# A change to a kernel

A Trainium2 kernel in raw Bass for eight cores. Each change is traced through the code before it is run; then its result is given, and at the end why.

## The inputs

The reference program's inputs, by name, type and shape, before any split over the cores:

~~~text
L0_attn_x: float32 [4, 2048, 256]
L0_attn_mask: bool [512, 512]
L0_attn_Wq: float32 [256, 256]
L0_attn_bq: float32 [256]
L0_attn_Wk: float32 [256, 256]
L0_attn_bk: float32 [256]
L0_attn_Wv: float32 [256, 256]
L0_attn_bv: float32 [256]
L0_attn_Wo: float32 [256, 256]
L0_attn_bo: float32 [256]
L0_ffn_w_gate: float32 [704, 256]
L0_ffn_w_up: float32 [704, 256]
L0_ffn_w_down: float32 [256, 704]
L0_c: float32 [4, 256]
L0_wmod: float32 [256, 1536]
~~~

## The kernel

This version passes the check below. Parts that the changes do not touch are left out, as marked.

~~~python
from contextlib import ExitStack
import concourse.bass as bass
from concourse import mybir
ALU = mybir.AluOpType
ACT = mybir.ActivationFunctionType
F32 = mybir.dt.float32
F32R = mybir.dt.float32r
AX_X = mybir.AxisListType.X
CORES = 8
P = 128
D = 256
COLUMNS = 17
DC = D // P
HEADS, DH = 16, 16
HPC = HEADS // DC
RG = 4
RW = P // RG
SETS = HEADS // RG
VE = DH + 1
FF = 704
FC = (FF + P - 1) // P
FL = FF - (FC - 1) * P
BLK = 16
SEQ = 2048
PAST = SEQ // 2 // P
OWN = SEQ // 2 // P
TILES = PAST + OWN
GT = 4
GW = GT * P
GROUPS = TILES // GT
# ... lines 31 to 34 left out
ROUND_K = float(2 ** 22 - 4)
# ... lines 36 to 39 left out
FFN_SLOT = TILES
# ... lines 41 to 45 left out
    for k, slot in zip(range(FC, UNITS), slots):
        table[slot] = table.get(slot, []) + [k]
ABS_IN = dict(ROUND_IN)
# ... lines 49 to 55 stand in the diff
def blocks(ap):
    return ap.rearrange("p (n b) -> p n b", b=BLK)
def per_block(ap, n):
    return ap.unsqueeze(2).broadcast_to([ap.shape[0], n, BLK])
def is_own(t):
    return PAST <= t < TILES
NO_JOBS = [[], [], [], []]
def front_jobs(s):
# ... lines 64 to 66 left out
    jobs = [[], [], ["xT0", "xT1"], []], [["q0"], [], ["q1", "k0"], ["k1"]], [["v0"], [], ["v1", "kt0"], ["kt1"]]
    if g < PAST // GT:
        return g, jobs[0] if s % GT == 2 else NO_JOBS
    return g, {1: jobs[0], 2: jobs[1] if g * GT >= PAST else NO_JOBS, 3: jobs[2] if g * GT >= PAST else NO_JOBS}.get(s % GT, NO_JOBS)
# ... lines 71 to 77 stand in the diff
        g, front = front_jobs(s)
        front = [[("front", g, j) for j in place] for place in front]
        jobs += front[0] + ([("mT", s - 2)] if is_own(s - 2) else []) + front[1] + front[2]
        jobs += ([("y", s - 2)] if is_own(s - 2) else []) + front[3]
        jobs += late.get(s, []) + [("weights",) + j for j in WEIGHT_JOBS_IN.get(s, [])]
# ... lines 83 to 91 left out
def adaln_block(nc, x_first, x_own, columns, kv_bias, rows_in, wqkvT, woT_in, w_gate, w_up, w_down, wmod, out):
# ... lines 93 to 95 left out
    with ExitStack() as ctx:
        prep = ExitStack()
        def sb(name, shape, dtype=F32, stack=ctx):
            return stack.enter_context(nc.sbuf_tensor(name, shape, dtype))
        def sem(name):
            return ctx.enter_context(nc.semaphore(name))
# ... lines 102 to 106 left out
        ident = sb("ident", [P, P])
# ... lines 108 to 114 left out
        flag, parity, headmask, bqk, cT = (small[:, lo:hi] for lo, hi in ((0, 1), (1, 3), (3, 11), (11, 15), (15, 17)))
        bqk1, bqkn = sb("bqk1", [P, 4]), sb("bqkn", [P, 4])
        mod_f = sb("mod_f", [P, 4])
        causal = sb("causal", [P, P])
# ... lines 119 to 129 left out
        vext = sb("vext", [P, 2, GT, HEADS, VE])
        sT = sb("sT", [P, 2, HEADS, P])
        state = sb("state", [P, 2, SETS, RG, RW])
        numT_sb = sb("numT_sb", [P, SETS, P])
        den, rden = sb("den", [P, HEADS]), sb("rden", [P, HEADS])
# ... lines 135 to 139 left out
        raw_gu = sb("raw_gu", [P, 2 * FC, D], stack=prep)
        raw_d = sb("raw_d", [P, DC, FF], stack=prep)
        wmod_sb = sb("wmod_sb", [P, DC, 6 * D], stack=prep)
        wo_raw = sb("wo_raw", [P, DC, D], stack=prep)
        siluT = sb("siluT", [P, DC], stack=prep)
        silu_rep = sb("silu_rep", [P, DC, P], stack=prep)
        brow = sb("brow", [2, 2 * D], stack=prep)
        ones, onesR = sb("ones", [2, P], stack=prep), sb("onesR", [2, P], F32R, prep)
# ... lines 148 to 154 stand in the diff
        gsign, gabs = sb("gsign", [P, D], stack=prep), sb("gabs", [P, D], stack=prep)
        amax, sclr, rcp, nsc = (sb(n, [P, UNITS, 2 * D // BLK], stack=prep) for n in ("amax", "sclr", "rcp", "nsc"))
        prep.close()
# ... lines 158 to 166 left out
        banks = ctx.enter_context(nc.psum_tensor("banks", [P, 8, 512], F32))
        score = banks[:, 0:4].rearrange("p b (h n) -> p b h n", n=P)
        numT = banks[:, 4, :].rearrange("p (j n) -> p j n", j=SETS)
        numer = banks[:, 4, :].rearrange("p (h e) -> p h e", e=RW)
        state_sum = banks[:, 5, 0:HEADS * VE].rearrange("p (c h e) -> p c h e", c=DC, e=VE)
        gu_ps = [banks[:, 3 * p:3 * p + 3].rearrange("p b n -> p (b n)") for p in range(2)]
        xT_ps = [banks[:, 3 * p, 0:D].rearrange("p (c n) -> p c n", c=DC) for p in range(2)]
        hTb_ps = [banks[:, 3 * p + 1, 0:(FC - FA) * P] for p in range(2)]
        hTa_ps, y_ps = banks[:, 6, 0:FA * P], banks[:, 7, 0:D]
        qa_ps = banks[:, 4, :]
        ha_ps = [gu_ps[p][:, 1024 - FA * P:1024 - FA * P + FF] for p in range(2)]
        in_x = [sem(f"in_x{g}") for g in range(GROUPS)]
        in_small, in_bias, in_rows, in_kv, in_q, in_wo, in_d = (
# ... lines 180 to 186 stand in the diff
        W = {n: sem("w_" + n) for n in names}
        names = """bn_ready stats_ready ve_ready rstd_ready nmr_ready xn_ready xT_ready hT_ready
            kvproj_ready vpast_ready kpast_ready qk_ready negative_ready exp_ready phi_ready q_one_ready
# ... lines 190 to 192 left out
        S = {n: sem("att_" + n) for n in names}
# ... lines 194 to 203 left out
        def weight_parts(job):
# ... lines 205 to 209 left out
            _, m, kc, part = job
# ... lines 211 to 216 left out
        def work(*job):
            return banks[:, BANK[job], :]
# ... lines 219 to 229 left out
        def _(sp):
# ... lines 231 to 239 left out
            sp.dma_start(wmod_sb[:, :, 0:2 * D], wmod[:, 0:2 * D].rearrange("(j p) d -> p j d", p=P)).then_inc(in_mod[0], 16)
# ... lines 241 to 245 left out
            sp.dma_start(wmod_sb[:, :, 2 * D:6 * D], wmod[:, 2 * D:6 * D].rearrange("(j p) d -> p j d", p=P)).then_inc(in_mod[1], 16)
# ... lines 247 to 252 left out
                sp.wait_ge(F["out"], T + 1)
                sp.dma_start(out_tiles[:, T, :], X[:, T, :]).then_inc(stored, 16)
            sp.wait_ge(stored, 16 * OWN)
# ... lines 256 to 261 stand in the diff
                nc.gpsimd.memset(ident[:], 0.0).then_inc(W["consts"], 1)
                nc.gpsimd.memset(causal[:], 1.0).then_inc(W["consts"], 1)
                nc.gpsimd.memset(mhalf[:], -0.5).then_inc(W["consts"], 1)
                nc.gpsimd.memset(ones[:], 1.0).then_inc(W["consts"], 1)
                nc.gpsimd.memset(minus_one[:], -1.0).then_inc(W["consts"], 1)
                nc.gpsimd.memset(state[:].rearrange("p a j r e -> p (a j r e)"), 0.0).then_inc(S["padded"], 1)
                pool.wait_ge(W["consts"], 5)
                nc.gpsimd.affine_select(out=ident[:], in_=ident[:], compare_op=ALU.not_equal, fill=1.0,
                                        base=0, pattern=[[-1, P]], channel_multiplier=1).then_inc(W["consts"], 1)
                nc.gpsimd.affine_select(out=causal[:], in_=causal[:], compare_op=ALU.is_ge, fill=0.0,
                                        base=0, pattern=[[1, P]], channel_multiplier=-1).then_inc(W["consts"], 1)
# ... lines 273 to 287 stand in the diff
            def fp4_divide(k):
                n = width[k] // BLK
                pool.wait_ge(W["rcp_ready"], k + 1)
                after(pool, W["q_ready"], k - 1)
                nc.gpsimd.tensor_tensor(blocks(qv[:, k % 2, 0:width[k]]), blocks(units[k]),
                                        per_block(rcp[:, k, 0:n], n), ALU.mult).then_inc(W["v_ready"], 1)
            def fp4_scale(k):
                n = width[k] // BLK
                pool.wait_ge(W["absmax_ready"], k + 1)
                nc.gpsimd.tensor_scalar(nsc[:, k, 0:n], amax[:, k, 0:n], -SIX, -TINY, ALU.mult, ALU.min).then_inc(W["nsc_ready"], 1)
                if k >= FC:
                    r = (k - FC) % DC
                    pool.wait_ge(W["gain_ready"], 1)
                    pool.wait_ge(W["nsc_ready"], 2 * k - FC + 1)
                    nc.gpsimd.tensor_tensor(nsc[:, k, 0:n], nsc[:, k, 0:n], gains[:, r:r + 1].broadcast_to([P, n]),
                                            ALU.mult).then_inc(W["nsc_ready"], 1)
                pool.wait_ge(W["nsc_ready"], k + 1 + max(0, k + 1 - FC))
                pool.wait_ge(W["q_ready"], k + 1)
                nc.gpsimd.tensor_tensor(blocks(units[k]), blocks(qa[:, k % 2, 0:width[k]]),
                                        per_block(nsc[:, k, 0:n], n), ALU.mult).then_inc(W["wq_ready"], 1)
            def weights_low(job):
                n = WEIGHT_JOBS.index(job)
                kc, lo, w = weight_parts(job)[1]
                pool.wait_ge(W["weightsH_ready"], n + 1)
                nc.gpsimd.tensor_tensor(guL[:, kc, lo:lo + w], gu_whole[:, lo % FF:lo % FF + w], guH[:, kc, lo:lo + w],
# ... lines 313 to 324 stand in the diff
                pool.wait_ge(W["gabo_step"], 3)
                nc.gpsimd.tensor_tensor(woT[:], wo_raw[:], ga_row[:].unsqueeze(1).broadcast_to([P, DC, D]),
                                        ALU.mult).then_inc(W["wo_ready"], 1)
                nc.gpsimd.tensor_tensor(gabo[:], bo_row, ga_row[:], ALU.mult).then_inc(W["gabo_ready"], 1)
            def attention(s):
                if is_own(s):
                    u = s - PAST
                    b = sT[:, u % 2, HPC:HEADS]
                    pool.wait_ge(S["copyB_ready"], u + 1)
                    nc.gpsimd.affine_select(out=b, in_=b, compare_op=ALU.is_ge, fill=0.0, base=0,
# ... lines 335 to 339 left out
            def feed_forward(T):
                def there(ahead):
                    return 0 <= T + ahead < OWN
                if there(2):
                    x, t = T % 2, (T + 2) % 4
                    nc.gpsimd.tensor_scalar(xnsc[:, t, :], xmax[:, t, :], -SIX, -TINY, ALU.mult, ALU.min).then_inc(F["xnsc"], 1)
# ... lines 346 to 348 left out
                    nc.gpsimd.tensor_tensor(blocks(xq[:, x, :]), blocks(xa[:, x, :]), per_block(xnsc[:, t, :], NX),
                                            ALU.mult).then_inc(F["xq"], 1)
                if there(3):
# ... lines 352 to 354 left out
                    nc.gpsimd.tensor_tensor(blocks(xv[:, w, :]), blocks(h2[:, u, :]), per_block(xr[:, u, :], NX),
                                            ALU.mult).then_inc(F["xv"], 1)
                if there(-1):
# ... lines 358 to 360 left out
                    nc.gpsimd.tensor_scalar(hnsc[:, t, :], hmax[:, t, :], -SIX, -TINY, ALU.mult, ALU.min).then_inc(F["hnsc"], 1)
                    pool.wait_ge(F["hnsc"], T)
                    for n, (lo, hi) in enumerate(pieces(T - 1)):
                        pool.wait_ge(F["hqn"], made(T - 1, n))
                        nc.gpsimd.tensor_tensor(blocks(ha[:, p, lo:hi]), blocks(ha[:, p, lo:hi]),
                                                per_block(hnsc[:, t, lo // BLK:hi // BLK], (hi - lo) // BLK),
                                                ALU.mult).then_inc(F["hq"], 1)
                if there(4):
                    x = T % 2
                    pool.wait_ge(F["xn"], T + 5)
                    nc.gpsimd.tensor_tensor(xc[:, x, :], f_xn[:, x, :], cb_row[:], ALU.mult).then_inc(F["xc"], 1)
                    pool.wait_ge(F["xc"], T + 5)
                    nc.gpsimd.tensor_tensor(h2[:, T % 4, :], xc[:, x, :], sb_row[:], ALU.add).then_inc(F["h2"], 1)
                if there(0):
                    for n, (lo, hi) in enumerate(pieces(T)):
                        pool.wait_ge(F["hr"], made(T, n))
                        after(pool, F["hs"], made(T - 2))
                        nc.gpsimd.tensor_tensor(blocks(hv[:, T % 2, lo:hi]), blocks(h[:, T % 2, lo:hi]),
                                                per_block(hr[:, T % 4, lo // BLK:hi // BLK], (hi - lo) // BLK),
                                                ALU.mult).then_inc(F["hv"], 1)
# ... lines 381 to 387 stand in the diff
                    if job[0] == "gu":
                        weights_low(job)
# ... lines 390 to 392 left out
                    fp4_scale(k)
                for k in DIVIDE_IN.get(s, []):
# ... lines 395 to 401 stand in the diff
                if is_own(s - 1):
                    pool.wait_ge(S["xn_ready"], (s - 1) // GT * GT + GT)
                    pool.wait_ge(W["gabo_ready"], 1)
                    nc.gpsimd.tensor_tensor(x_of(s - 1), x_of(s - 1), gabo[:], ALU.add).then_inc(S["xg_ready"], 1)
# ... lines 406 to 414 left out
        def _(act):
            def loads():
                act.dma_start(small[:], columns).then_inc(in_small, 16)
                act.dma_start(brow[:], kv_bias).then_inc(in_bias, 16)
            def condition():
# ... lines 420 to 425 stand in the diff
                nc.scalar.activation(kvbH[:], brow[:], ACT.Copy)
                nc.scalar.activation(onesR[:], ones[:], ACT.Copy).then_inc(W["kvbH_ready"], 1)
            def exponential_ahead():
                act.wait_ge(W["consts"], 5)
                nc.scalar.activation(early[:], minus_one[:], ACT.Exp)
# ... lines 431 to 437 stand in the diff
                if n == 0:
                    nc.scalar.activation(ga_row[:], b[:, 0:D], ACT.Copy)
                    nc.scalar.activation(sb_row[:], b[:, D:2 * D], ACT.Copy).then_inc(W["rows_ready"], 1)
                else:
                    nc.scalar.activation(cb_row[:], b[:, 0:D], ACT.Copy, bias=1.0).then_inc(W["rows_ready"], 1)
            def fp4_abs(k):
# ... lines 444 to 450 left out
                nc.scalar.activation(a, qv[:, k % 2, 0:width[k]], ACT.Abs, scale=ROUND_K).then_inc(W["a_ready"], 1)
            def weights_high(job):
                n = WEIGHT_JOBS.index(job)
                b = work("weights", *job)
                act.wait_ge(W["weights_full"], n + 1)
                kind, parts = weight_parts(job)
                if kind == "gu":
                    kc, lo, w = parts
                    after(act, W["guL_ready"], last_of_part(n))
                    nc.scalar.activation(guH[:, kc, lo:lo + w], b[:, 0:w], ACT.Copy)
                    last = nc.scalar.activation(gu_whole[:, lo % FF:lo % FF + w], b[:, 0:w], ACT.Copy)
# ... lines 462 to 465 left out
            def norm(g):
# ... lines 467 to 469 left out
                for k in range(GT):
                    nc.scalar.activation(xn[:, k, :], x_of(GT * g + k), ACT.Identity, scale=rstd[:, g, k:k + 1],
                                         bias=nmr[:, g, k:k + 1]).then_inc(S["xn_ready"], 1)
            def modulate(g, ch):
                act.wait_ge(S["xT_ready"], 2 * g + ch + 1)
                if g == 0:
                    act.wait_ge(W["mod_ready"], 1)
                if g >= 2:
                    act.wait_ge(S["kvproj_ready"], GT * (g - 1))
                nc.scalar.activation(hT[:, g % 2, ch, :], work("front", g, f"xT{ch}"), ACT.Identity,
                                     scale=mod_f[:, 2 + ch:3 + ch], bias=mod_f[:, ch:ch + 1]).then_inc(S["hT_ready"], 1)
            def past_values(t):
# ... lines 482 to 486 left out
                nc.scalar.activation(vext[:, par, k, :, 0:DH], b[:, D:2 * D].rearrange("p (h e) -> p h e", e=DH), ACT.Identity,
                                     scale=flag).then_inc(S["vpast_ready"], 1)
            def negative(g, j):
                n = 4 * (g - PAST // GT)
                act.wait_ge(S["qk_ready"], n + j + 1)
                if n + j == 0:
                    act.wait_ge(W["bqk_ready"], 1)
                after(act, S["phi_ready"], n - 1 + j)
                nc.scalar.activation(ex[:, j % 2, :], work("front", g, QK[j]), ACT.Relu,
                                     scale=-1.0, bias=bqkn[:, j:j + 1]).then_inc(S["negative_ready"], 1)
            def exponential(g, j):
                act.wait_ge(S["negative_ready"], 4 * (g - PAST // GT) + j + 1)
                nc.scalar.activation(ex[:, j % 2, :], ex[:, j % 2, :], ACT.Exp, scale=-1.0).then_inc(S["exp_ready"], 1)
# ... lines 500 to 506 left out
            def keys(g, j):
                act.wait_ge(S["kt_ready"], 2 * (g - PAST // GT) + j + 1)
                nc.scalar.activation(ktok[:, g % 2, 2 * j:2 * j + 2, :],
                                     work("front", g, f"kt{j}").rearrange("p (t d) -> p t d", t=2),
                                     ACT.Copy).then_inc(S["ktok_ready"], 1)
            def attention(s):
# ... lines 513 to 522 left out
                if is_own(s):
                    u = s - PAST
                    act.wait_ge(S["score_ready"], u + 1)
                    nc.scalar.activation(sT[:, u % 2, HPC:HEADS].rearrange("p h n -> p (h n)"),
                                         banks[:, 2:4].rearrange("p b n -> p (b n)"), ACT.Copy).then_inc(S["copyB_ready"], 1)
                if "q0" in jobs:
                    exponential(g, 0)
                if is_own(s - 2):
                    u = s - 2 - PAST
                    act.wait_ge(S["mT_ready"], u + 1)
                    nc.scalar.activation(mergedT[:, u % 2].rearrange("p c n -> p (c n)"), work("mT", s - 2)[:, 0:D],
                                         ACT.Copy).then_inc(S["mergedT_ready"], 1)
                if is_own(s - 1):
# ... lines 536 to 538 left out
                    nc.scalar.activation(numT_sb[:], numT, ACT.Copy).then_inc(S["numTsb_ready"], 1)
# ... lines 540 to 549 left out
            def feed_forward(T):
                def there(ahead):
                    return 0 <= T + ahead < OWN
                if there(-2):
# ... lines 554 to 556 left out
                    nc.scalar.activation(hqTH[:, p, 0:FA, :].rearrange("p c n -> p (c n)"), hTa_ps, ACT.Copy).then_inc(F["hqTHa"], 1)
                    act.wait_ge(F["hTb"], T - 1)
                    nc.scalar.activation(hqTH[:, p, FA:FC, :].rearrange("p c n -> p (c n)"), b, ACT.Copy).then_inc(F["hqTHb"], 1)
                if there(2):
                    act.wait_ge(F["xv"], T + 3)
                    after(act, F["xq"], T + 1)
                    nc.scalar.activation(xa[:, T % 2, :], xv[:, T % 2, :], ACT.Abs, scale=ROUND_K).then_inc(F["xa"], 1)
                if there(-1):
                    for n, (lo, hi) in enumerate(pieces(T - 1)):
                        act.wait_ge(F["hv"], made(T - 1, n))
                        nc.scalar.activation(ha_ps[(T - 1) % 2][:, lo:hi], hv[:, (T - 1) % 2, lo:hi], ACT.Abs,
                                             scale=ROUND_K).then_inc(F["ha"], 1)
# ... lines 569 to 572 left out
                if there(1):
                    act.wait_ge(F["xT"], T + 2)
                    after(act, F["gu"], T)
                    nc.scalar.activation(xqTH[:, (T + 1) % 2], xT_ps[(T + 1) % 2], ACT.Copy).then_inc(F["xTH"], 1)
                if there(4):
                    act.wait_ge(S["nmr1_ready"], (T + 4) // 2 + 1)
                    after(act, F["xc"], T + 3)
                    nc.scalar.activation(f_xn[:, T % 2, :], X[:, T + 4, :], ACT.Identity, scale=rstd1[:, T + 4:T + 5],
                                         bias=nmr1[:, T + 4:T + 5]).then_inc(F["xn"], 1)
# ... lines 582 to 593 stand in the diff
                if s >= 0:
                    attention(s)
                for k in ABS_IN.get(s, []):
# ... lines 597 to 607 left out
        def _(pe):
            emptied = [None] * 8
            def take(bank, until):
# ... lines 611 to 613 left out
                return banks[:, bank, :]
# ... lines 615 to 620 left out
            def start_job(job):
                bank = BANK[job]
                if job[0] == "mod":
                    b = take(bank, (W["mod_ready"], 1))
                    pe.wait_ge(W["silu_ready"], 2)
                    pe.wait_ge(in_mod[0], 16)
                    mod_columns(b, range(4)).then_inc(W["mod_full"], 1)
                elif job[0] == "gain":
                    b = take(bank, (W["gain_copied"], 1))
                    pe.wait_ge(in_mod[1], 16)
                    mod_columns(b, (10, 11)).then_inc(W["gain_full"], 1)
                elif job[0] == "rows":
                    n = job[1]
                    b = take(bank, (W["rows_ready"], n + 1))
                    lo, w = ((2 * D, 2 * D), (4 * D, D))[n]
                    for kc in range(DC):
                        last = nc.tensor.matmul(b[:, 0:w], silu_rep[:, kc, :], wmod_sb[:, kc, lo:lo + w],
                                                start=(kc == 0), stop=(kc == DC - 1))
                    last.then_inc(W["rows_full"], 1)
            def weight_job(job):
                n = WEIGHT_JOBS.index(job[1:])
                b = take(BANK[job], (W["weightsH_ready"], n + 1) if n < GU_JOBS else (W["wdL_ready"], n - GU_JOBS + 1))
                if job[1] == "wd":
                    pe.wait_ge(W["wq_ready"], FC + DC if job[2] == 0 else UNITS)
                    for k in range(2):
                        f = 2 * job[2] + k
                        rows = P if f < FC - 1 else FL
                        for r in range(DC):
                            last = nc.tensor.transpose(b[0:rows, k * D + r * P:k * D + (r + 1) * P],
                                                       raw_d[:, r, f * P:f * P + rows], ident[:])
                else:
                    _, _, m, kc, part = job
                    for j in (range(4) if part == 0 else range(4, FC)):
                        rows = P if j < FC - 1 else FL
                        pe.wait_ge(W["wq_ready"], (FC * m + j) // 2 + 1)
                        col = (j - 4 * part) * P
                        last = nc.tensor.transpose(b[:, col:col + rows], raw_gu[0:rows, FC * m + j, kc * P:(kc + 1) * P],
                                                   ident[0:rows, 0:rows])
                last.then_inc(W["weights_full"], 1)
            def past_projection(t):
# ... lines 661 to 669 left out
                if t == 0:
                    pe.wait_ge(W["kvb_parts_ready"], 1)
                nc.tensor.matmul(b, onesR[:], kvb_parts[:], start=False, stop=True).then_inc(S["kvproj_ready"], 1)
            def front(g, job):
                bank, o = BANK[("front", g, job)], g - PAST // GT
                if job in ("xT0", "xT1"):
                    ch = int(job[2])
                    b = take(bank, (S["hT_ready"], 2 * g + (ch + 1 if g else DC)))
                    if g == 0:
                        pe.wait_ge(W["consts"], 7)
# ... lines 680 to 711 left out
            def scores(t):
                for ch in range(DC):
                    for r in range(RG):
                        rows = slice(32 * r, 32 * r + 32)
# ... lines 716 to 746 left out
            def add_state(t):
                par, k = (t // GT) % 2, t % GT
                if t < PAST:
                    pe.wait_ge(S["kpast_ready"], t + 1)
                    if t == 0:
                        pe.wait_ge(W["onecol_ready"], 1)
                elif k == 0:
                    pe.wait_ge(S["vext_ready"], 2 * (t // GT - PAST // GT) + 2)
                    pe.wait_ge(S["ktok_ready"], 2 * (t // GT - PAST // GT) + 2)
                for ch in range(DC):
                    last = nc.tensor.matmul(state_sum[:, ch].rearrange("p h e -> p (h e)"), ktok[:, par, k, ch * P:(ch + 1) * P],
                                            vext[:, par, k, HPC * ch:HPC * (ch + 1), :].rearrange("p h e -> p (h e)"),
                                            start=(t == 0 and ch == 0), stop=(t == TILES - 2 and ch == DC - 1), skip_group_check=True)
                last.then_inc(S["kv_ready"], 1)
            def attention(s):
# ... lines 762 to 775 left out
                if is_own(s - 2):
# ... lines 777 to 779 left out
                    for ch in range(DC):
                        last = nc.tensor.transpose(b[:, ch * P:(ch + 1) * P], merged[:, u2 % 2, ch * P:(ch + 1) * P], ident[:])
                    last.then_inc(S["mT_ready"], 1)
                if is_own(s - 1):
# ... lines 784 to 790 stand in the diff
                    pe.wait_ge(S["mergedT_ready"], u2 + 1)
                    if u2 == 0:
# ... lines 793 to 801 left out
            def feed_forward(T):
# ... lines 803 to 832 left out
                if there(-2):
# ... lines 834 to 839 left out
                    for n, (a, w, f) in enumerate(products):
                        rows = P if f < FC - 1 else FL
                        if f == FA and a is hqTH and w is wdH:
                            pe.wait_ge(F["hqTLb"], T - 1)
                        last = nc.tensor.matmul(y_ps, a[0:rows, p, f, :], w[0:rows, f, :],
                                                start=(n == 0), stop=(n == len(products) - 1))
                    last.then_inc(F["y"], 1)
                if there(-1):
# ... lines 848 to 854 left out
                    for f in range(FA):
                        last = nc.tensor.transpose(hTa_ps[:, f * P:(f + 1) * P], ha[:, p, f * P:(f + 1) * P], ident[:])
                    last.then_inc(F["hTa"], 1)
                    pe.wait_ge(F["hq"], made(T - 1))
# ... lines 859 to 868 stand in the diff
                    front(0, job[2])
                else:
                    start_job(job)
                keep_warm(KEEP_WARM.get(job[-1], 0))
            for s in range(0, LAST_SLOT):
                attention(s)
                for job in JOBS.get(s, []):
                    if job[0] in ("gain", "rows"):
# ... lines 877 to 879 left out
                if s == TILES:
# ... lines 881 to 884 left out
        def _(dve):
            def modulation():
                b = work("mod")
# ... lines 888 to 899 stand in the diff
                dve.wait_ge(step, first + 1)
                nc.vector.tensor_tensor(gabs[:, 0:w], gabs[:, 0:w], g, ALU.max).then_inc(step, 1)
                dve.wait_ge(step, first + 2)
                nc.vector.scalar_tensor_tensor(out=g, in0=gsign[:, 0:w], scalar=-1.0, in1=gabs[:, 0:w],
# ... lines 904 to 910 stand in the diff
                if k in (0, FC // 2):
                    dve.wait_ge(in_gu[k // (FC // 2)], 16 * 2)
                    dve.wait_ge(W["zeroed"], 2)
# ... lines 914 to 918 left out
                nc.vector.tensor_scalar(sclr[:, k, 0:n], amax[:, k, 0:n], SIX * TIE, TINY, ALU.mult, ALU.max).then_inc(W["scale_ready"], 1)
                dve.wait_ge(W["scale_ready"], k + 1)
                nc.vector.reciprocal(rcp[:, k, 0:n], sclr[:, k, 0:n]).then_inc(W["rcp_ready"], 1)
            def fp4_round(k):
# ... lines 923 to 926 left out
                nc.vector.scalar_tensor_tensor(out=qs[:, 0:w], in0=a, scalar=ROUND_C,
                                               in1=qv[:, k % 2, 0:w], op0=ALU.max, op1=ALU.add).then_inc(W["s_ready"], 1)
                dve.wait_ge(W["s_ready"], k + 1)
                after(dve, W["wq_ready"], k - 1)
                nc.vector.scalar_tensor_tensor(out=qa[:, k % 2, 0:w], in0=a, scalar=ROUND_C,
                                               in1=qs[:, 0:w], op0=ALU.max, op1=ALU.subtract).then_inc(W["q_ready"], 1)
# ... lines 933 to 939 left out
            def stats(g):
# ... lines 941 to 949 left out
                nc.vector.tensor_scalar(var_eps[:, g], mv[:, g, :, 1], LN_EPS, None, ALU.add).then_inc(S["ve_ready"], 1)
            def norm_shift(g):
                dve.wait_ge(S["rstd_ready"], g + 1)
                nc.vector.scalar_tensor_tensor(out=nmr[:, g], in0=mv[:, g, :, 0], scalar=-1.0, in1=rstd[:, g],
                                               op0=ALU.mult, op1=ALU.mult).then_inc(S["nmr_ready"], 1)
            def first_norm():
                dve.wait_ge(S["rstd_ready"], 1)
                for k in range(GT):
                    nc.vector.tensor_scalar(xn[:, k, :], x_of(k), mv[:, 0, k, 0:1], rstd[:, 0, k:k + 1], ALU.subtract,
                                            ALU.mult).then_inc(S["xn_ready"], 1)
            def first_modulate():
                dve.wait_ge(S["xT_ready"], 2)
                dve.wait_ge(W["mod_ready"], 1)
                nc.vector.tensor_scalar(hT[:, 0, 1, :], work("front", 0, "xT1"), mod_f[:, 3:4], mod_f[:, 1:2], ALU.mult,
                                        ALU.add).then_inc(S["hT_ready"], 1)
# ... lines 965 to 969 left out
            def phi(g, j):
# ... lines 971 to 974 left out
                nc.vector.scalar_tensor_tensor(out=phiT[:, g % 2, j, :], in0=work("front", g, QK[j]),
                                               scalar=bqk1[:, j:j + 1], in1=ex[:, j % 2, :],
                                               op0=ALU.add, op1=ALU.max).then_inc(S["phi_ready"], 1)
# ... lines 978 to 1050 left out
            def feed_forward(T):
                def there(ahead):
                    return 0 <= T + ahead < OWN
                if there(-3):
                    dve.wait_ge(F["y"], T - 2)
                    nc.vector.tensor_tensor(X[:, T - 3, :], y_ps, X[:, T - 3, :], ALU.add).then_inc(F["out"], 1)
                if there(-2):
                    p, b = T % 2, hTb_ps[T % 2]
                    dve.wait_ge(F["hqTHa"], T - 1)
                    nc.vector.tensor_tensor(hqTL[:, p, 0:FA, :].rearrange("p c n -> p (c n)"), hTa_ps,
                                            hqTH[:, p, 0:FA, :].rearrange("p c n -> p (c n)"), ALU.subtract).then_inc(F["hqTLa"], 1)
                    dve.wait_ge(F["hqTHb"], T - 1)
                    nc.vector.tensor_tensor(hqTL[:, p, FA:FC, :].rearrange("p c n -> p (c n)"), b,
                                            hqTH[:, p, FA:FC, :].rearrange("p c n -> p (c n)"), ALU.subtract).then_inc(F["hqTLb"], 1)
                x, u = T % 2, (T + 3) % 4
                if there(2):
                    dve.wait_ge(F["xa"], T + 3)
                    after(dve, F["xqn"], T + 2)
                    nc.vector.scalar_tensor_tensor(out=xs[:], in0=xa[:, x, :], scalar=ROUND_C, in1=xv[:, x, :],
                                                   op0=ALU.max, op1=ALU.add).then_inc(F["xs"], 1)
# ... lines 1071 to 1074 left out
                if there(2):
                    dve.wait_ge(F["xs"], T + 3)
                    nc.vector.scalar_tensor_tensor(out=xa[:, x, :], in0=xa[:, x, :], scalar=ROUND_C, in1=xs[:],
                                                   op0=ALU.max, op1=ALU.subtract).then_inc(F["xqn"], 1)
                if there(3):
                    dve.wait_ge(F["xmax"], T + 4)
                    nc.vector.tensor_scalar(xsc[:, u, :], xmax[:, u, :], SIX * TIE, TINY, ALU.mult, ALU.max).then_inc(F["xsc"], 1)
                parts = list(enumerate(pieces(T - 1))) if there(-1) else [(0, None)]
                for n, columns_ in parts:
                    if there(-1):
# ... lines 1085 to 1088 left out
                        nc.vector.scalar_tensor_tensor(out=hs[:, lo:hi], in0=ha_ps[p][:, lo:hi], scalar=ROUND_C, in1=hv[:, p, lo:hi],
                                                       op0=ALU.max, op1=ALU.add).then_inc(F["hs"], 1)
# ... lines 1091 to 1093 left out
                    if there(-1):
                        dve.wait_ge(F["hs"], made(T - 1, n))
                        nc.vector.scalar_tensor_tensor(out=ha[:, p, lo:hi], in0=ha_ps[p][:, lo:hi], scalar=ROUND_C, in1=hs[:, lo:hi],
                                                       op0=ALU.max, op1=ALU.subtract).then_inc(F["hqn"], 1)
                if there(0):
                    t = T % 4
                    for n, (lo, hi) in enumerate(pieces(T)):
                        m, of_blocks = made(T, n), slice(lo // BLK, hi // BLK)
                        dve.wait_ge(F["sg"], T + 1)
                        nc.vector.tensor_tensor(h[:, T % 2, lo:hi], h[:, T % 2, lo:hi], gu_ps[T % 2][:, FF + lo:FF + hi],
                                                ALU.mult).then_inc(F["h"], 1)
                        if there(1) and hi == FF:
                            dve.wait_ge(F["xTH"], T + 2)
                            nc.vector.tensor_tensor(xqTL[:, (T + 1) % 2], xT_ps[(T + 1) % 2], xqTH[:, (T + 1) % 2],
                                                    ALU.subtract).then_inc(F["xTL"], 1)
# ... lines 1109 to 1112 left out
                        nc.vector.tensor_scalar(hsc[:, t, of_blocks], hmax[:, t, of_blocks], SIX * TIE, TINY, ALU.mult,
# ... lines 1114 to 1116 left out
                elif there(1):
                    dve.wait_ge(F["xTH"], T + 2)
                    nc.vector.tensor_tensor(xqTL[:, (T + 1) % 2], xT_ps[(T + 1) % 2], xqTH[:, (T + 1) % 2],
                                            ALU.subtract).then_inc(F["xTL"], 1)
            def fp4_steps(s):
                for k in ROUND_IN.get(s, []):
# ... lines 1123 to 1131 stand in the diff
            for s in range(-1, LAST_SLOT):
                for job in WEIGHT_JOBS_IN.get(s - 1, []):
                    if job[0] == "wd":
# ... lines 1135 to 1172 left out
    for core in range(CORES):
# ... lines 1174 to 1184 left out
~~~

## The check

Each version is built for the chip and then run in the instruction-level simulator with its race detector on. The run must end, and the outputs must be finite and agree with the reference within bounds. A version can fail by a data race, a semaphore race, a deadlock, NaN or inf, wrong values, a read of memory that it has not written, or a refusal by the build. The simulator fills memory that was never written with NaN and refuses most reads of bytes that still belong to an earlier tile.

## Change 1, to the kernel above

~~~diff
--- before.py
+++ after.py
@@ -49,7 +49,7 @@
 WEIGHT_JOBS_IN = {4: [("gu", 0, 0, 0)], 5: [("gu", 0, 1, 0), ("gu", 0, 0, 1)], 6: [("gu", 0, 1, 1)], 7: [("gu", 1, 0, 0)],
                   8: [("gu", 1, 1, 0)], 9: [("gu", 1, 0, 1), ("gu", 1, 1, 1)], 11: [("wd", 0)], 13: [("wd", 1)], 14: [("wd", 2)]}
 STATS_IN, NORM_IN = {0: 2, 3: 3}, {0: 1, 3: 2, 6: 3}
-WARM_UP, KEEP_WARM = 16, {"mod": 2, "xT1": 3}
+WARM_UP, KEEP_WARM = 22, {"mod": 2, "xT1": 3}
 WEIGHT_JOBS = [job for s in sorted(WEIGHT_JOBS_IN) for job in WEIGHT_JOBS_IN[s]]
 GU_JOBS = sum(job[0] == "gu" for job in WEIGHT_JOBS)
 WD_JOBS = len(WEIGHT_JOBS) - GU_JOBS
@@ -71,7 +71,7 @@
 def work_banks():
     bank, turn = {}, 0
     start = [("mod",), ("front", 0, "xT0"), ("front", 0, "xT1")]
-    late = {3: [("gain",)], 4: [("rows", 0)], 5: [("rows", 1)]}
+    late = {4: [("rows", 0)], 5: [("rows", 1)], 6: [("gain",)]}
     order = {-1: start}
     for s in range(TILES + 2):
         jobs = [("kv", s)] if s < PAST else []
@@ -148,7 +148,7 @@
         kvbH, kvb_rest = sb("kvbH", [2, 2 * D], F32R, prep), sb("kvb_rest", [2, 2 * D], stack=prep)
         kvb_parts = sb("kvb_parts", [2, 2 * D], F32R, prep)
         ga_row = sb("ga_row", [P, D], stack=prep)
-        gains = sb("gains", [P, DC], stack=prep)
+        gains, gcol = sb("gains", [P, DC], stack=prep), sb("gcol", [P, 2, DC], stack=prep)
         qv, qa = (sb(n, [P, 2, 2 * D], stack=prep) for n in ("qv", "qa"))
         qs = sb("qs", [P, 2 * D], stack=prep)
         gu_whole = sb("gu_whole", [P, FF], stack=prep)
@@ -180,7 +180,7 @@
             sem(n) for n in ("in_small", "in_bias", "in_rows", "in_kv", "in_q", "in_wo", "in_d"))
         in_gu = [sem("in_gate"), sem("in_up")]
         in_mod = [sem(f"in_mod{j}") for j in range(2)]
-        names = """consts zeroed silu_ready bqk_ready onecol_ready mod_full mod_ready kvb_ready
+        names = """warm_ready consts zeroed silu_ready bqk_ready onecol_ready mod_full mod_ready kvb_ready
             kvbH_ready kvb_step kvb_parts_ready gain_full gain_copied gain_step gain_ready rows_full rows_ready gabo_step gabo_ready
             wo_ready absmax_ready scale_ready nsc_ready rcp_ready v_ready a_ready s_ready q_ready wq_ready
             weights_full weightsH_ready guL_ready wdL_ready""".split()
@@ -256,6 +256,8 @@
         @block.gpsimd
         def _(pool):
             def constants():
+                nc.gpsimd.memset(numT_sb[:, 0, :], 1.0).then_inc(W["warm_ready"], 1)
+                pool.wait_ge(W["warm_ready"], 1)
                 for m in range(2):
                     nc.gpsimd.memset(raw_gu[FL:P, FC * m + FC - 1, :], 0.0).then_inc(W["zeroed"], 1)
                 pool.wait_ge(W["zeroed"], 2)
@@ -273,15 +275,6 @@
             def biases_one():
                 pool.wait_ge(in_bias, 16)
                 nc.gpsimd.tensor_scalar(brow[:, 0:D], brow[:, 0:D], 1.0, None, ALU.add).then_inc(W["kvb_ready"], 1)
-            def biases_low():
-                pool.wait_ge(W["kvbH_ready"], 1)
-                pool.wait_ge(W["consts"], 7)
-                nc.gpsimd.tensor_tensor(kvb_rest[:], brow[:], kvbH[:], ALU.subtract).then_inc(W["kvb_step"], 1)
-                pool.wait_ge(W["kvb_step"], 1)
-                nc.gpsimd.tensor_scalar(brow[:], kvbH[:], ident[0:2, 0:1], None, ALU.mult).then_inc(W["kvb_step"], 1)
-                nc.gpsimd.tensor_scalar(kvb_rest[:], kvb_rest[:], ident[0:2, 1:2], None, ALU.mult).then_inc(W["kvb_step"], 1)
-                pool.wait_ge(W["kvb_step"], 3)
-                nc.gpsimd.tensor_tensor(kvb_parts[:], kvb_rest[:], brow[:], ALU.add).then_inc(W["kvb_parts_ready"], 1)
             def front_rstd(g):
                 pool.wait_ge(S["ve_ready"], g + 1)
                 nc.gpsimd.tensor_tensor(rstd[:, g], var_eps[:, g], mhalf[:], ALU.pow).then_inc(S["rstd_ready"], 1)
@@ -313,12 +306,12 @@
                                         ALU.subtract).then_inc(W["guL_ready"], 1)
             def gain_columns():
                 pool.wait_ge(W["gain_copied"], 1)
-                nc.gpsimd.tensor_scalar(gsign[:, 0:DC], gains[:], 0.0, 2.0, ALU.is_ge, ALU.mult).then_inc(W["gain_step"], 1)
-                nc.gpsimd.tensor_scalar(gabs[:, 0:DC], gabs[:, 0:DC], 0.25, None, ALU.max).then_inc(W["gain_step"], 1)
+                nc.gpsimd.tensor_scalar(gcol[:, 0], gains[:], 0.0, 2.0, ALU.is_ge, ALU.mult).then_inc(W["gain_step"], 1)
+                nc.gpsimd.tensor_scalar(gcol[:, 1], gcol[:, 1], 0.25, None, ALU.max).then_inc(W["gain_step"], 1)
                 pool.wait_ge(W["gain_step"], 2)
-                nc.gpsimd.tensor_scalar(gsign[:, 0:DC], gsign[:, 0:DC], -1.0, None, ALU.add).then_inc(W["gain_step"], 1)
+                nc.gpsimd.tensor_scalar(gcol[:, 0], gcol[:, 0], -1.0, None, ALU.add).then_inc(W["gain_step"], 1)
                 pool.wait_ge(W["gain_step"], 3)
-                nc.gpsimd.tensor_tensor(gains[:], gsign[:, 0:DC], gabs[:, 0:DC], ALU.mult).then_inc(W["gain_ready"], 1)
+                nc.gpsimd.tensor_tensor(gains[:], gcol[:, 0], gcol[:, 1], ALU.mult).then_inc(W["gain_ready"], 1)
             def output_weights():
                 pool.wait_ge(in_wo, 16)
                 pool.wait_ge(in_rows, 16)
@@ -381,7 +374,6 @@
             constants()
             biases_one()
             front_rstd(0)
-            biases_low()
             front_rstd(1)
             for s in range(-1, LAST_SLOT):
                 for job in WEIGHT_JOBS_IN.get(s - 1, []):
@@ -395,7 +387,7 @@
                     fp4_divide(k)
                 if s in STATS_IN:
                     front_rstd(STATS_IN[s])
-                if s == 5:
+                if s == 8:
                     gain_columns()
                 if s == GAIN_SLOT + 1:
                     output_weights()
@@ -420,6 +412,11 @@
                 act.wait_ge(in_small, 16)
                 nc.scalar.activation(siluT[:], cT, ACT.Silu).then_inc(W["silu_ready"], 1)
                 nc.scalar.activation(silu_rep[:], cT.unsqueeze(2).broadcast_to([P, DC, P]), ACT.Silu).then_inc(W["silu_ready"], 1)
+            def biases():
+                nc.scalar.activation(bqk1[:], bqk, ACT.Copy, bias=1.0)
+                nc.scalar.activation(bqkn[:], bqk, ACT.Copy, scale=-1.0).then_inc(W["bqk_ready"], 1)
+                nc.scalar.activation(vext[:, :, :, :, DH:VE].rearrange("p a t h e -> p (a t) (h e)"),
+                                     flag.unsqueeze(1).broadcast_to([P, 2 * GT, HEADS]), ACT.Copy).then_inc(W["onecol_ready"], 1)
             def biases_high():
                 act.wait_ge(W["kvb_ready"], 1)
                 act.wait_ge(W["consts"], 5)
@@ -431,7 +428,7 @@
             def gain_columns():
                 act.wait_ge(W["gain_full"], 1)
                 nc.scalar.activation(gains[:], work("gain")[:, 0:DC], ACT.Copy)
-                nc.scalar.activation(gabs[:, 0:DC], work("gain")[:, 0:DC], ACT.Abs).then_inc(W["gain_copied"], 1)
+                nc.scalar.activation(gcol[:, 1], work("gain")[:, 0:DC], ACT.Abs).then_inc(W["gain_copied"], 1)
             def rows(n):
                 act.wait_ge(W["rows_full"], n + 1)
                 b = work("rows", n)
@@ -582,12 +579,13 @@
             loads()
             condition()
             biases_high()
+            biases()
             modulate(0, 0)
             exponential_ahead()
             for s in range(-1, LAST_SLOT):
                 for job in WEIGHT_JOBS_IN.get(s - 1, []):
                     weights_high(job)
-                if s == 4:
+                if s == 7:
                     gain_columns()
                 if s in (5, 6):
                     rows(s - 5)
@@ -784,7 +782,9 @@
                     numerators(s - 1)
                 for job in jobs[1] + jobs[2]:
                     front(g, job)
-                if 1 <= s < TILES:
+                if 2 <= s <= PAST:
+                    add_state(s - 2)
+                if PAST <= s < TILES:
                     add_state(s - 1)
                 if is_own(s - 2):
                     b = take(BANK[("y", s - 2)], (S["x1_ready"], u2 + 1))
@@ -859,10 +859,10 @@
                     for f in range(FA, FC):
                         last = nc.tensor.transpose(hTb_ps[p][:, (f - FA) * P:(f - FA + 1) * P], ha[:, p, f * P:(f + 1) * P], ident[:])
                     last.then_inc(F["hTb"], 1)
-            pe.wait_ge(W["consts"], 7)
             def keep_warm(n):
-                for _ in range(n):
-                    nc.tensor.matmul(banks[:, 7, 0:P], ident[:], causal[:], start=True, stop=True)
+                for i in range(n):
+                    nc.tensor.matmul(numT[:, i % SETS, :], numT_sb[:, 0, :], numT_sb[:, 0, :], start=True, stop=True)
+            pe.wait_ge(W["warm_ready"], 1)
             keep_warm(WARM_UP)
             for job in JOBS[-1]:
                 if job[0] == "front":
@@ -888,12 +888,16 @@
                 dve.wait_ge(W["mod_full"], 1)
                 nc.vector.tensor_copy(mod_f[:, 0:2], b[:, 0:2])
                 nc.vector.tensor_scalar(mod_f[:, 2:4], b[:, 2:4], 1.0, None, ALU.add).then_inc(W["mod_ready"], 1)
-            def biases():
-                dve.wait_ge(in_small, 16)
-                nc.vector.tensor_scalar(bqk1[:], bqk, 1.0, None, ALU.add)
-                nc.vector.tensor_scalar(bqkn[:], bqk, -1.0, None, ALU.mult).then_inc(W["bqk_ready"], 1)
-                nc.vector.tensor_copy(vext[:, :, :, :, DH:VE].rearrange("p a t h e -> p (a t) (h e)"),
-                                      flag.unsqueeze(1).broadcast_to([P, 2 * GT, HEADS])).then_inc(W["onecol_ready"], 1)
+            def biases_low():
+                dve.wait_ge(W["kvbH_ready"], 1)
+                dve.wait_ge(W["consts"], 7)
+                nc.vector.tensor_tensor(kvb_rest[:], brow[:], kvbH[:], ALU.subtract).then_inc(W["kvb_step"], 1)
+                dve.wait_ge(W["kvb_step"], 1)
+                nc.vector.tensor_scalar(brow[:], kvbH[:], ident[0:2, 0:1], None, ALU.mult).then_inc(W["kvb_step"], 1)
+            def bias_parts():
+                dve.wait_ge(W["kvb_step"], 2)
+                nc.vector.scalar_tensor_tensor(out=kvb_parts[:], in0=kvb_rest[:], scalar=ident[0:2, 1:2], in1=brow[:],
+                                               op0=ALU.mult, op1=ALU.add).then_inc(W["kvb_parts_ready"], 1)
             def guarded(g, w, step, done, first):
                 nc.vector.tensor_scalar(gsign[:, 0:w], g, 0.0, 2.0, ALU.is_ge, ALU.mult)
                 nc.vector.tensor_scalar(gabs[:, 0:w], g, -1.0, 0.25, ALU.mult, ALU.max).then_inc(step, 1)
@@ -904,7 +908,6 @@
                                                op0=ALU.add, op1=ALU.mult).then_inc(done, 1)
             def gain_row():
                 dve.wait_ge(W["rows_ready"], 1)
-                dve.wait_ge(W["gain_ready"], 1)
                 guarded(ga_row[:], D, W["gabo_step"], W["gabo_step"], 0)
             def fp4_scales(k):
                 n = width[k] // BLK
@@ -1123,9 +1126,10 @@
                     fp4_round(k)
                 for k in SCALE_IN.get(s, []):
                     fp4_scales(k)
-            biases()
             stats(0)
+            biases_low()
             first_norm()
+            bias_parts()
             modulation()
             first_modulate()
             stats(1)
~~~

### Trace

1. Hunks in order.
- `WARM_UP` 16 → 22.
- `late`: gain job from slot 3 to slot 6; rows stay at 4 and 5.
- New prep buffer `gcol` [P, 2, 2].
- New semaphore `warm_ready`.
- Pool `constants` first memsets `numT_sb[:, 0, :]`, then waits for it.
- Pool `biases_low` is removed, with its call.
- Pool `gain_columns` uses `gcol` in place of `gsign`/`gabs`; its call moves from s == 5 to s == 8.
- ACT gains `biases` (bqk1, bqkn, ones column of `vext`), called after `biases_high`.
- ACT `gain_columns` writes `gcol[:, 1]` at s == 7 (was 4).
- PE `add_state` for past tiles 0..6 is one slot later.
- `keep_warm` writes bank 4 (`numT`) from `numT_sb`; it waits on `warm_ready` instead of `consts`.
- DVE loses `biases`, gains `biases_low` and `bias_parts`; `gain_row` loses its `gain_ready` wait.

2. Warm-up operands. The pool memset fills [128, 128] fp32 of `numT_sb` and increments `warm_ready` to 1. PE waits for 1 before the first matmul and reads exactly `numT_sb[:, 0, :]`, so nothing unwritten is read. Output `numT[:, i % SETS, :]` with i = 0..21 stays in columns 0..511 of bank 4, 128 per matmul, start and stop set. Both operands are fp32 in SBUF. The later writer, ACT `activation(numT_sb[:], numT, ACT.Copy)`, runs for own tiles, far downstream of PE matmuls.

3. Does PE still wait for `ident`? The removed `consts` 7 wait stood before warm-up. The mod job uses `siluT` and `wmod_sb`, guarded by `silu_ready` 2 and `in_mod[0]`. The first transposes are in `front(0, "xT0")`, with `if g == 0: pe.wait_ge(W["consts"], 7)`. That line replaces the lost wait, for xT1 and all later PE uses as well.

4. Does bank 4 collide? Warm matmuls run first (22), after mod (2) and after xT1 (3). Bank 4 is also `qa_ps`, which by its name may hold the absolute values of `fp4_abs`; the line choosing `a` is left out, as are the slots of `ABS_IN`. ACT at -1 has waited only for `xT_ready` 1 (`modulate(0, 0)`), which does not cover the last three warm matmuls. From slot 0 on, `attention(s)` precedes the abs loop, and the values of tile 0 can only be read after `kvproj_ready`, raised by a PE matmul issued after those three. The Trainium skill's TensorE page has MATMULs start and complete in program order, so that increment covers them. Whether an abs stands before such a wait cannot be read from the printed lines. Slot 4 is the first to need `wq_ready` 2, so nothing forces an abs at -1. It remains a possible race, not an established one.

5. Bias split on DVE. `biases_low` waits `kvbH_ready` 1 and `consts` 7. It subtracts into `kvb_rest` (step 1), waits 1, then overwrites `brow` (step 2). The wait orders the overwrite against the subtract's read. ACT's read of `brow` for `kvbH` precedes the onesR activation that raises `kvbH_ready` on a strict FIFO queue. `bias_parts` waits 2, so both inputs are complete, and computes kvb_rest·ident[0:2,1:2] + brow. Row 0 holds the high part and row 1 the rest, equal to the old sum. All operands start at partition 0 in SBUF; the pointer scalar is [2, 1] fp32. `kvb_parts_ready` reaches 1, as PE expects.

6. Startup cycle? DVE: stats(0) gives `ve_ready`, then it waits for `kvbH_ready`. ACT needs `kvb_ready` and `consts` 5. Pool raises those in `constants` and `biases_one`, before any wait on DVE. Pool then waits `ve_ready` 1, already given, and raises `rstd_ready` for `first_norm`. Pool's wait in `front_rstd(1)` needs stats(1), reached after `modulation` and `first_modulate`, which need PE and ACT work and, of Pool, only what it does before that wait. There is no ring.

7. ACT `biases`. `condition` already waited `in_small` 16. Copy with immediate bias 1.0 gives bqk + 1; Copy with scale -1 gives -bqk. The ones column copy is [128, 8, 16] on both sides and raises `onecol_ready`, which PE waits for at t == 0. `negative` on ACT waits `bqk_ready`; DVE `phi` uses `bqk1`, and its `ex` input comes from ACT's later exponential. The `phi` wait lines are left out, but that input must be waited for on any schedule.

8. DVE lost `wait_ge(in_small, 16)`. What else on DVE reads `small`? Anything after `modulation` follows `mod_full`, which PE raised after `silu_ready` 2, which ACT raised after `in_small`. Before that, DVE's printed reads are of `mv`, `rstd`, `x`, `ident` and the bias buffers. The chain covers the removed wait.

9. Gain buffers. `gain_row` no longer waits `gain_ready`; the old reason was shared `gsign`/`gabs`. Now ACT writes `gains` and `gcol[:, 1]`, and pool makes `gcol[:, 0]` and clamps `gcol[:, 1]` (step 2), subtracts one (step 3), multiplies to `gains`. The counts 2 and 3 match their three increments. No `gsign` or `gabs` access remains in the column path.

10. Gain timing. PE issues gain in slot 6, ACT copies at s = 7, pool finishes at s = 8. In PE's slot 6 list gain precedes the weights job, so ACT's `weights_high` at s = 7 finds its matmuls issued before it turns to the gain copy. Pool's loop puts `fp4_scale` before `gain_columns` in one slot. A unit k ≥ 6 scaled at s ≤ 8 would wait for `gain_ready` that pool itself raises later, a hang. The slot tables are left out. The consumers are wd jobs: slot 11 needs `wq_ready` 8, slot 13 needs 10. Gate/up's sixth unit is needed only at slot 9. Scaling unit 6 at 9 or later fits, but is not shown.

11. Banks for gain. The `BANK` table is built from the same JOBS order with `take` waiting on the previous occupant. Slot 6 gains one job beside its q/k and kv jobs. A next occupant of gain's bank waits on `gain_copied`, raised at ACT s = 7. The bank list is left out, so the turn length cannot be counted.

12. `add_state` trips. Slots 2..8 do t = 0..6; slot 8 also does t = 7; slots 9..15 do 8..14. Each t appears once, in order. start at t = 0 and stop at t = 14 = TILES - 2 still hit. `kv_ready` is 8 after slot 8, as before. Parity reuse: own group 2 values are projected in slot 7, and tiles 0..3 are added by slot 5. Group 3 reuses parity 1 from slot 11, and tiles 4..7 are added by slot 8. Bank 5 keeps its single accumulation group.

13. Space and overlay. `gcol` adds 16 bytes per partition inside prep. Its last use is pool slot 8, and the feed-forward buffers come into use from slot `FFN_SLOT` - 4 = 12 on, so the overlay is not strained by what is printed.

14. Weighing. No printed line yields a certain fault. The residual risks are a pool self-wait on `gain_ready` if unit 6 is scaled by slot 8, then bank 4 shared between the last warm matmuls and an early ACT write. The riskiest new access is the warm write to bank 4; the PE-ordered `kvproj_ready` increment closes it if ACT waits for it before the first abs. The forecast is a pass.

Verdict before the run: it passes the check (chance of passing: 73 in 100).

### Result

The version failed with a data race.

~~~text
RaceCondition: Single-core race (core 0)
READ(wmod_sb) without proper synchronization with prior op WRITE(wmod_sb) that updates in_mod1 to 16, but this READ only waited on in_mod1 >= 0. The prior op is SDMA packets on HWDGE queue of SP (qSPDynamicHW) engines 0,1,2,3,4,5,6,7,8,9,10,11,12,13,14,15 (#8 on engine 0).
Prior Instruction I-60 :  SP DMACopy out=[dt.float32@wmod_sb_set+512:[[3072, 128], [1536, 2], [1, 1024]]] in=[dt.float32@wmod_set+512:[[1536, 128], [196608, 2], [1, 1024]]] queue=qSPDynamicHW mode=Copy oob_is_err=True cce_op=AluOpType.bypass single_packet=False ant_dge_precooked=True  update:S[in_mod1]+=16
Current Instruction I-991 :  PE Matmult wait:S[att_kpast_ready]>=2 out=[dt.float32@banks_set+3072:[[4096, 128], [1, 512]]] in=[dt.float32@wmod_sb_set+512:[[3072, 128], [1, 512]], dt.float32@silu_rep_set:[[256, 128], [1, 128]]] start_tensor_calc=True stop_tensor_calc=False tile_size=(128, 128) tile_position=(0, 0) 
~~~

## Trying a fix

The message pairs SP's write of `wmod_sb` columns 512 to 1535 (`in_mod1` to 16) with a PE matmul whose moving operand is `wmod_sb` at offset 512, 512 wide, against `silu_rep` at 0. In `start_job` that is `("rows", 0)`, with `kc` 0, `lo` = 2 * D = 512 and `w` = 512. The rows branch has no wait on `in_mod[1]`; only the gain branch has one. With gain in slot 3 and rows in 4 and 5, PE had passed that wait before either rows job. The new `late` line puts gain in slot 6, so `("rows", 0)` runs with that count seen only as 0; the wait `att_kpast_ready` >= 2 is likely the one that `take` issues. A repair can make PE wait for 16 before `("rows", 0)`. In the rows branch it keeps gain late and also covers `("rows", 1)`.

~~~diff
--- before.py
+++ after.py
@@ -631,4 +631,5 @@
                     n = job[1]
                     b = take(bank, (W["rows_ready"], n + 1))
+                    pe.wait_ge(in_mod[1], 16)
                     lo, w = ((2 * D, 2 * D), (4 * D, D))[n]
                     for kc in range(DC):
~~~

PE now waits for the full 16 before either rows job reads the second load, and its later gain matmuls follow in queue order. The load is issued by SP and passed the same wait one slot earlier before the change, so a new ring is unlikely. No count or space changes. A second fault may still be hidden: a unit from `FC` up scaled by slot 8, or an early write to bank 4. Neither shows in the printed lines. Chance of passing: 86 in 100.

The patched version passed the check.

The run bears out that the missing wait before the rows jobs was the fault and that no other was hidden behind it as far as the check sees; the patched version was not run on a chip. The patch cures it and keeps gain in slot 6. The waits in `("rows", 1)` and gain are now redundant and add no order. Moving gain back ahead of slot 4 would also mend it, but gives up that part of the change. That `take` issues the wait on `att_kpast_ready` was a guess at left-out lines.

## Why change 1 failed

The deciding rule is in the DMA page of the Trainium skill: a DMA's data has landed only once its semaphore has the full count of 16. Before the change the gain job's wait, earlier in PE's program order, gave the rows jobs that guarantee. Without it nothing printed orders the load before their read, so a chip could use bytes that the load has not yet written. Whether the load has landed by then depends on timing, so harm there is possible, not certain (not run).

The trace in hindsight. The forecast was wrong. Step 1 recorded "gain job from slot 3 to slot 6; rows stay at 4 and 5", but steps 10 and 11 followed gain only to its consumers and banks. No step asked which waits the gain branch had been holding for the jobs it now follows. Step 3 named the mod job's `in_mod[0]` and never looked for `in_mod[1]`. The rows branch stands in the printed code directly below the gain branch, and reading the two with the new `late` shows the gap. The assumption was that a moved job needs only its own inputs and consumers checked.

Step 14's "No printed line yields a certain fault" is therefore false. Its two leading risks, the scale of unit 6 and bank 4, were not reported by the check. The patched version touches neither and passed.

To carry over. When a job moves later in an engine's queue, list the waits inside it and find every job it used to precede that relied on them, such as one that reads or writes the same buffer; each such job needs that wait, or something else that gives the same order, ahead of it.
